# A change to a kernel

A Trainium2 kernel in Tile. Each change is traced through the code before it is run; then its result is given, and at the end why.

## The inputs

The reference program's inputs, by name, type and shape:

~~~text
x: float32 [32, 128, 128]
cond_1024: float32 [32, 128]
L0_cond_weight: float32 [128, 128]
L0_attn_W_qkv: float32 [128, 3072]
L0_attn_W_out: float32 [1024, 128]
L0_cond2_W_f: float32 [128, 128]
L0_cond2_b_f: float32 [128]
L0_cond2_W_i: float32 [128, 128]
L0_cond2_b_i: float32 [128]
L0_cond2_W_h: float32 [128, 128]
L0_cond2_b_h: float32 [128]
L0_ffn_cn_w1: float32 [128, 128]
L0_ffn_cn_b1: float32 [128]
L0_ffn_cn_w2: float32 [128, 64]
L0_ffn_cn_b2: float32 [64]
L0_ffn_cn_w3: float32 [64, 32]
L0_ffn_cn_b3: float32 [32]
L0_ffn_cn_w4: float32 [32, 1]
L0_ffn_cn_b4: float32 [1]
L0_ffn_gc_w1: float32 [128, 64]
L0_ffn_gc_b1: float32 [64]
L0_ffn_gc_w2: float32 [64, 32]
L0_ffn_gc_b2: float32 [32]
L0_ffn_gc_w3: float32 [32, 1]
L0_ffn_gc_b3: float32 [1]
L0_ffn_adaptive_range: float32 [1]
L1_cond_gate_w: float32 [384, 4]
L1_cond_gate_b: float32 [4]
L1_cond_time_w: float32 [128, 8]
L1_cond_time_b: float32 [8]
L1_cond_ew1: float32 [4, 128, 512]
L1_cond_eb1: float32 [4, 512]
L1_cond_ew2: float32 [4, 512, 128]
L1_cond_eb2: float32 [4, 128]
L1_cond_sw1: float32 [128, 512]
L1_cond_sb1: float32 [512]
L1_cond_sw2: float32 [512, 128]
L1_cond_sb2: float32 [128]
L1_attn_Wq: float32 [128, 128]
L1_attn_bq: float32 [128]
L1_attn_Wk: float32 [128, 128]
L1_attn_bk: float32 [128]
L1_attn_Wv: float32 [128, 128]
L1_attn_bv: float32 [128]
L1_attn_gamma: float32 [128]
L1_attn_beta: float32 [128]
L1_cond2_base_layer: float32 [128, 128]
L1_cond2_w1: float32 [128, 128]
L1_cond2_b1: float32 [128]
L1_cond2_w2: float32 [128, 2048]
L1_cond2_b2: float32 [2048]
L1_cond2_ln_g: float32 [128]
L1_cond2_ln_b: float32 [128]
L1_ffn_slot_init: float32 [64, 128]
L1_ffn_w1: float32 [256, 64]
L1_ffn_b1: float32 [64]
L1_ffn_w2: float32 [64, 64]
L1_ffn_b2: float32 [64]
L1_ffn_tau: float32 [1]
L1_ffn_Wih: float32 [384, 128]
L1_ffn_Whh: float32 [384, 128]
L1_ffn_bih: float32 [384]
L1_ffn_bhh: float32 [384]
L1_ffn_wq: float32 [128, 32]
L1_ffn_bq: float32 [32]
L1_ffn_wk: float32 [128, 32]
L1_ffn_bk: float32 [32]
L1_ffn_wv: float32 [128, 128]
L1_ffn_bv: float32 [128]
L1_ffn_ln_g: float32 [128]
L1_ffn_ln_b: float32 [128]
L1_ffn_wvp: float32 [128, 128]
L1_ffn_bvp: float32 [128]
L1_ffn_wo: float32 [128, 128]
L1_ffn_bo: float32 [128]
~~~

## The kernel

This version passes the check below. Parts that the changes do not touch are left out, as marked.

~~~python
import math
from contextlib import ExitStack
import numpy as np
import concourse.bacc as bacc
import concourse.bass as bass
import concourse.tile as tile
from concourse import mybir
from concourse.bass_utils import run_bass_kernel_spmd
F32 = mybir.dt.float32
BF16 = mybir.dt.bfloat16
U32 = mybir.dt.uint32
I32 = mybir.dt.int32
AF = mybir.ActivationFunctionType
ALU = mybir.AluOpType
AX = mybir.AxisListType
P = 128
B = 32
S = 128
D = 128
NT = B * S
CB = 4
CH = CB * S
NCH = NT // CH
NEG = -1e30
IMM = -3.0e38
LH = S // 3
def _rows(a):
    a = np.asarray(a)
    out = np.zeros((P, a.shape[1]), np.float32)
    out[: a.shape[0]] = a
    return out
def _col(v):
    v = np.asarray(v)
    return v.reshape(v.shape[0], 1)
def _rep(v, n=P):
    v = np.asarray(v).reshape(1, -1)
    return np.broadcast_to(v, (n, v.shape[1]))
def _const_causal():
    q, k = np.arange(P)[:, None], np.arange(P)[None, :]
    return np.where(k <= q, 0.0, NEG).astype(np.float32)
def _const_twist():
    t = np.zeros((P, P), np.float32)
    for j in range(P):
        t[(j + 64) % P, j] = 1.0 if j < 32 or j >= 96 else -1.0
    return t
def _const_headmask():
    p, j = np.arange(P)[:, None] % 32 // 8, np.arange(4)[None, :]
    return np.where(p == j, 1.0 / math.sqrt(8.0), 0.0).astype(np.float32)
def _const_rankmask():
    p, j = np.arange(P)[:, None] // 8, np.arange(16)[None, :]
    return (p == j).astype(np.float32)
def _const_reset():
    r = np.ones((P, CH), np.float32)
    r[:, ::S] = 0.0
    return r
def _const_before():
    e, j = np.arange(4)[:, None], np.arange(4)[None, :]
    return np.broadcast_to((j < e).astype(np.float32).reshape(1, 16), (2 * CB, 16))
EW = 512 + 512 + 4 + 1 + S
# ... lines 60 to 72 left out
def _packs(i):
    g = lambda n: np.asarray(i[n])
    f = lambda n: g("L1_ffn_" + n)
    cond = g("cond_1024")
    c = lambda n: g("L1_cond_" + n)
    n0 = lambda n: g("L0_ffn_" + n)
    base = [
        ("ident", np.eye(P, dtype=np.float32)),
# ... lines 81 to 92 left out
        ("cn_b2", _col(np.tile(n0("cn_b2"), 2))),
        ("cn_b3", _col(np.tile(n0("cn_b3"), 2))),
# ... lines 95 to 109 left out
        ("f_b1", _col(np.tile(f("b1"), 2))),
# ... lines 111 to 123 left out
    mix = [
# ... lines 125 to 130 left out
        ("cn_w3", np.tile(n0("cn_w3"), (2, 1))),
        ("cn_w4", np.tile(np.broadcast_to(n0("cn_w4"), (32, P)), (2, 1))),
# ... lines 133 to 137 left out
    moe = [
# ... lines 139 to 142 left out
        ("before", _const_before()),
        ("experts", _rep(np.arange(4, dtype=np.float32), 2 * CB)),
        ("row0", 4.0 * np.arange(P, dtype=np.float32)[:, None]),
        ("sw1", c("sw1")),
# ... lines 147 to 159 left out
    ffn = [
        ("f_w1a", f("w1")[:D]),
        ("f_w1b", np.tile(f("w1")[D:], (1, 2))),
        ("f_w2", np.tile(f("w2"), (2, 1))),
# ... lines 164 to 177 left out
class Staggered:
    def __init__(self, *lags):
        self.lags, self.items, self.t = lags, [], 0
    def push(self, *stages):
        self.items.append(stages)
        self._step()
    def _step(self):
        for k, lag in enumerate(self.lags):
            n = self.t - lag
            if 0 <= n < len(self.items) and k < len(self.items[n]) and self.items[n][k]:
                self.items[n][k]()
        self.t += 1
    def flush(self):
        for _ in range(max(self.lags)):
            self._step()
def program(ctx, tc, out, xT, packs, where):
    nc = tc.nc
    pinned = []
    class Pinned:
        def __init__(self, engine):
            self.engine = engine
        def __getattr__(self, name):
            f = getattr(self.engine, name)
            def call(*args, **kwargs):
                ins = f(*args, **kwargs)
                return tc.keep_in_program_order(ins) if pinned else ins
            return call
    V, G, A, T = Pinned(nc.vector), nc.gpsimd, nc.scalar, Pinned(nc.tensor)
    wpool = ctx.enter_context(tc.tile_pool(name="weights", bufs=1))
    psum = ctx.enter_context(tc.tile_pool(name="psum", bufs=1, space=bass.MemoryType.PSUM))
    small = ctx.enter_context(tc.tile_pool(name="small", bufs=1))
    loaded = {}
    def load(name, pool, eng):
        ap = packs[name]
        t = pool.tile([P, ap.shape[1]], F32, tag="w_" + name, name="w_" + name)
        n = ap.shape[1]
        step = 2048
        for c0 in range(0, n, step):
            c1 = min(n, c0 + step)
            eng.dma_start(t[:, c0:c1], ap[:, c0:c1])
        loaded[name] = t
    def w(name):
        pack, rows, c0, n = where[name]
        return loaded[pack][:rows, c0 : c0 + n]
    RING = "AABBBCCC"
    turn = {"all": 0, "scores": 0}
    short = []
    def bank(tag):
        return psum.tile([P, 512], F32, tag="ps" + tag, name="ps", bufs=RING.count(tag))
    def ps():
        if short:
            return bank("C")
        turn["all"] += 1
        return bank(RING[(turn["all"] - 1) % 8])
    def ps_scores():
        turn["scores"] += 1
        return bank(RING[(turn["scores"] - 1) % 5])
    def mm(out_, lhsT, rhs, start=True, stop=True):
        T.matmul(out_, lhsT=lhsT, rhs=rhs, start=start, stop=stop)
    def inner(ap, n):
        return ap.unsqueeze(2).to_broadcast([ap.shape[0], ap.shape[1], n])
    def outer(ap, n):
        return ap.unsqueeze(1).to_broadcast([ap.shape[0], n, ap.shape[1]])
    def tt(eng, out_, a, b, op):
        eng.tensor_tensor(out_, a, b, op)
    X = wpool.tile([P, NT], F32, tag="X", name="X")
    load("base", wpool, nc.sync)
    for g in range(NCH):
        (nc.sync if g % 2 else nc.scalar).dma_start(X[:, bass.ts(g, CH)], xT[:, bass.ts(g, CH)])
    def col(g):
        return X[:, bass.ts(g, CH)]
    def b3(ap):
        return ap.rearrange("p (b s) -> p b s", s=S)
# ... lines 251 to 254 left out
    def stile(shape, name):
        return small.tile(shape, F32, tag=name, name=name)
    def rstd_of(var, shape, name, eps):
        t = stile(shape, name)
        V.tensor_scalar(t, var, eps, None, ALU.add)
        A.activation(t, t, AF.Sqrt)
        V.reciprocal(t, t)
        return t
# ... lines 263 to 282 left out
    def act(*args, **kwargs):
        return tc.keep_in_program_order(A.activation(*args, **kwargs))
    silu_c = stile([P, B], "silu_c")
    mpool = ctx.enter_context(tc.tile_pool(name="mixs", bufs=2))
    with (
        tc.tile_pool(name="a0w", bufs=1) as aw,
        tc.tile_pool(name="a0", bufs=2) as pool,
    ):
# ... lines 291 to 297 left out
        ident16 = wpool.tile([P, P], BF16, tag="ident16", name="ident16")
        V.tensor_copy(ident16, ident)
        causal16 = aw.tile([P, P], BF16, tag="causal16", name="causal16")
        V.tensor_copy(causal16, causal)
        zeros = wpool.tile([P, S], F32, tag="zeros", name="zeros")
        G.memset(zeros, 0.0)
        def const(name, src, scale):
            t = stile([P, 1], name)
            V.tensor_scalar(t, src, scale, None, ALU.mult)
            return t
# ... lines 308 to 312 left out
        def modulated(g):
            bs = slice(g * CB, (g + 1) * CB)
            xs = pool.tile([P, CH], F32, tag="xs", name="xs", bufs=1)
            tt(G, b3(xs), b3(col(g)), inner(ysT[:, bs], S), ALU.mult)
            p = ps()
            mm(p, w("cond_w"), xs)
            hTs[g] = pool.tile([P, CH], F32, tag="hT", name="hT")
            tt(V, b3(hTs[g]), b3(p), inner(dT[:, bs], S), ALU.mult)
        def projections(h):
            g, u = h // 2, h % 2
            qks[h], vs[h] = {}, {}
            def qk(i):
                c0 = (4 * u + i // 2) * P + (i % 2) * 1024
                p = ps()
                mm(p, w_qkv[:, c0 : c0 + P], hTs[g])
                t = pool.tile([P, CH], F32, tag="qk", name="qk", bufs=16)
                act(t, p, AF.Copy, scale=1.0 if i % 2 else 0.125)
                qks[h][i] = t
            def vv(b):
                c0 = 2048 + u * 512
                p = ps()
                mm(p, hTs[g][:, bass.ts(b, S)], w_qkv[:, c0 : c0 + 512])
                t = pool.tile([P, 8, 64], F32, tag="v", name="v", bufs=8)
                act(t, p.rearrange("p (h d) -> p h d", d=64), AF.Copy)
                vs[h][b] = t
            return [lambda i=i: qk(i) for i in range(8)] + [lambda b=b: vv(b) for b in range(4)]
        def unit(h, b):
            g = h // 2
            cs = bass.ts(b, S)
            at = {}
            if b == 0:
                oTs[h] = pool.tile([P, 4, CH], F32, tag="oT", name="oT")
            def scores():
# ... lines 346 to 352 left out
                s = pool.tile([P, 8, S], F32, tag="s_sb", name="s_sb", bufs=5)
                nm = pool.tile([P, 8], F32, tag="s_max", name="s_max", bufs=5)
# ... lines 355 to 359 left out
                sm = pool.tile([P, 8], F32, tag="s_sum", name="s_sum", bufs=5)
                half = pool.tile([P, 8, 64], F32, tag="s_half", name="s_half")
# ... lines 362 to 367 left out
            def turned():
                pT = pool.tile([P, 8, S], F32, tag="pT", name="pT", bufs=3)
                for par in range(2):
                    p = ps()
                    for i in range(4):
                        T.transpose(p[:, bass.ts(i, S)], at["s"][:, 4 * par + i, :], ident)
                    if par:
                        V.tensor_copy(pT[:, 4:8], b3(p))
                    else:
                        act(pT[:, 0:4], b3(p), AF.Copy)
                at["pT"] = pT
            def values():
                p = ps()
                for i in range(4):
                    for par in range(2):
                        mm(p[64 * par : 64 * par + 64, bass.ts(i, S)], vs[h][b][:, 2 * i + par, :], at["pT"][:, 4 * par + i, :])
                V.tensor_copy(oTs[h][:, :, cs], b3(p))
            def projected():
                u = h % 2
                p = ps()
                for m in range(4):
                    mm(p, w_out[:, bass.ts(4 * u + m, D)], oTs[h][:, m, :], start=(m == 0), stop=(m == 3))
                tt(V, col(g), col(g), p, ALU.add)
            return [scores, turned, values] + ([projected] if b == CB - 1 else [])
        Fs = {}
        def recurrence(g, three):
            bs = slice(g * CB, (g + 1) * CB)
            F = mpool.tile([P, CH], F32, tag="F", name="F", bufs=3)
            I, C, R = three
# ... lines 397 to 408 left out
            for k in range(2):
                V.reciprocal(R[:, bass.ts(k, CH // 2)], R[:, bass.ts(k, CH // 2)])
            yield
            tt(V, F, F, R, ALU.mult)
# ... lines 413 to 427 left out
        def twisted(g0, cyc, turned):
# ... lines 429 to 432 left out
            def first():
                at["h1"] = []
                for g in gs:
                    p = ps()
                    mm(p, w("cn_w1"), Fs[g])
                    h1 = mpool.tile([P, CH], F32, tag="h1", name="h1")
                    act(h1, p, AF.Gelu, bias=w("cn_b1"))
                    at["h1"].append(h1)
                if cyc == 0:
                    gct = mpool.tile([P, nb], F32, tag="gct", name="gct")
# ... lines 443 to 447 left out
                    at["g1"] = mpool.tile([64, nb], F32, tag="g1", name="g1")
                    act(at["g1"], p[:64, :nb], AF.Gelu, bias=w("gc_b1"))
            def second():
                p = ps()
                for k in range(2):
                    mm(p[64 * k : 64 * k + 64], w("cn_w2"), at["h1"][k])
                at["h2"] = mpool.tile([P, CH], F32, tag="h2", name="h2", bufs=1)
                act(at["h2"], p, AF.Gelu, bias=w("cn_b2"))
                if cyc == 0:
                    p = ps()
                    mm(p[:32, :nb], w("gc_w2"), at["g1"])
                    at["g2"] = mpool.tile([32, nb], F32, tag="g2", name="g2")
                    act(at["g2"], p[:32, :nb], AF.Gelu, bias=w("gc_b2"))
            def third():
# ... lines 462 to 465 left out
                at["h3"] = mpool.tile([64, CH], F32, tag="h3", name="h3", bufs=1)
                act(at["h3"], p[:64], AF.Gelu, bias=w("cn_b3"))
                if cyc == 0:
                    p = ps()
                    mm(p[:, :nb], w("gc_w3"), at["g2"])
                    tg = mpool.tile([P, nb], F32, tag="tg", name="tg")
                    act(tg, p[:, :nb], AF.Tanh, bias=hb3, scale=0.5)
                    cBs[g0] = mpool.tile([P, nb], F32, tag="cB", name="cB")
                    V.tensor_scalar(cBs[g0], tg, ar7, 0.1, ALU.mult, ALU.add)
            def fourth():
# ... lines 476 to 479 left out
                for k, g in enumerate(gs):
                    th = mpool.tile([P, CH], F32, tag="th", name="th")
# ... lines 482 to 484 left out
                    F, TF = Fs[g], turned[k]
                    if cyc == 0:
                        p = ps()
                        mm(p, w("twist"), F)
                        TF = p
                    if cyc < 2:
                        v = mpool.tile([P, CH], F32, tag="h1", name="v")
                        tt(G, v, th, F, ALU.mult)
                    tt(V, th, th, TF, ALU.mult)
                    tt(G if k else V, F, F, th, ALU.add)
                    if cyc < 2:
                        tt(V if cyc == 0 else G, turned[k], TF, v, ALU.subtract)
                    if cyc == 2:
                        tt(G, col(g), col(g), Fs[g], ALU.add)
# ... lines 499 to 501 left out
        def routed(g0):
            nb = 2 * CB
            bs = slice(g0 * CB, g0 * CB + nb)
            def rt(shape, name, dt=F32):
                return mpool.tile(shape, dt, tag="r_" + name, name="r_" + name, bufs=1)
            seg = rt([P, 3, nb], "seg")
            x3 = X[:, g0 * CH : (g0 + 2) * CH].rearrange("p (b s) -> p b s", s=S)
            for k, (s0, s1) in enumerate(((0, LH), (LH, 2 * LH), (2 * LH, S))):
                V.tensor_reduce(seg[:, k, :], x3[:, :, s0:s1], AX.X, ALU.add)
# ... lines 511 to 553 left out
            hotx = rt([nb, 2, 4], "hotx")
            tt(V, hotx, hot, outer(w("experts"), 2), ALU.mult)
            V.tensor_reduce(pick[:, 0:2], hotx, AX.X, ALU.add)
            tt(V, hotx, hot, outer(gl, 2), ALU.mult)
# ... lines 558 to 564 left out
            rows = small.tile([P, 2, nb], U32, tag=f"rows{g0}", name="rows")
# ... lines 566 to 579 left out
                    V,
                    xab[:, k].rearrange("p b r -> p r b"),
                    p[:, bass.ts(k, 256)].rearrange("p (r b) -> p r b", b=B),
                    inner(w("a_b2")[:, 8 * k : 8 * k + 8], B),
                    ALU.add,
                )
            p = ps()
            for k in range(2):
                T.transpose(
                    p[:, bass.ts(k, P)], xab[:, 1, 16 * k : 16 * k + 16, :].rearrange("p b r -> p (b r)"), ident
                )
            V.tensor_copy(xbT, p[:, :256].rearrange("p (k d) -> p k d", d=P))
            smean = stile([P, 1], "smean")
            V.tensor_reduce(smean, w("f_slotT"), AX.X, ALU.add)
            V.tensor_scalar(smean, smean, 1.0 / NS, None, ALU.mult)
            p = ps()
            mm(p[:, 0:1], w("f_w1b"), smean)
            tt(V, cb1, p[:, 0:1], w("f_b1"), ALU.add)
            V.tensor_scalar(itau, w("f_tau"), -1.0, None, ALU.mult)
            tt(V, itau, itau, w("f_tau"), ALU.max)
            V.tensor_scalar(itau, itau, 0.1, None, ALU.add)
            V.reciprocal(itau, itau)
            V.tensor_scalar(b2t, w("f_b2"), itau, None, ALU.mult)
            tt(V, bg, w("f_bih"), w("f_bhh"), ALU.add)
            V.tensor_scalar(bg, bg, 0.5, None, ALU.mult)
            p = ps()
            mm(p[:, :NS], w("f_whh")[:, 2 * P : 3 * P], w("f_slotT"))
            V.tensor_scalar(ghn, p[:, :NS], w("f_bhh")[:, 2:3], 0.5, ALU.add, ALU.mult)
            p = ps()
            mm(p[:, :P], w("f_wvpT"), w("f_wo"))
            V.tensor_copy(wvo, p[:, :P])
            bx = stile([P, P], "cw2")
            V.tensor_scalar(bx, ones, w("f_bvp"), None, ALU.mult)
            p = ps()
            mm(p[:, :P], bx, w("f_wo"))
            tt(V, bvo, p[:, :P], w("f_bo"), ALU.add)
        NS = 64
        xab = stile([P, 2, B, 8], "xab")
        xbT = stile([P, 2, P], "xbT")
        cb1 = stile([P, 1], "cb1")
        itau = stile([P, 1], "itau")
        b2t = stile([P, NS], "b2t")
        bg = stile([P, 3], "bg")
        ghn = stile([P, NS], "ghn")
        wvo = stile([P, P], "wvo")
        bvo = stile([P, P], "bvo")
        cBs = {}
        NH = 2 * NCH
        modulated(0)
        for piece in projections(0):
            piece()
        pipe = Staggered(0, 3, 4, 5)
        turned = {}
        running = []
        for h in range(NH + 1):
            pieces = projections(h + 1) if h + 1 < NH else []
            for b in range(CB):
                if h < NH:
                    pipe.push(*unit(h, b))
                else:
                    pipe.push()
                for gen in list(running):
                    if next(gen, gen) is gen:
                        running.remove(gen)
                if b == 1 and 3 <= h < NH and h % 2 == 1:
                    gen = recurrence((h - 3) // 2, [pool.tile([P, CH], F32, tag="rec%d" % i, name="rec", bufs=1) for i in range(3)])
                    next(gen)
                    running.append(gen)
                if b == 0 and h % 2 == 0 and h + 2 < NH:
                    modulated(h // 2 + 1)
                work = []
                k = h - 6
                if b == 2 and k >= 0 and k % 4 < 3:
                    if k % 4 == 0:
                        turned = [pool.tile([P, CH], F32, tag="tw%d" % i, name="tw", bufs=1) for i in range(2)]
                    work = twisted(2 * (k // 4), k % 4, turned)
                    if h == NH:
                        prepared()
                if b == 3 and 0 <= k < NH - 6 and k % 4 == 2:
                    running.append(routed(2 * (k // 4)))
                for i in range(4):
                    if work:
                        work[i]()
                    if i < 3 and pieces:
                        pieces[3 * b + i]()
        pipe.push()
    with tc.tile_pool(name="l1", bufs=1) as pool:
        hmask = w("hmask")
        V1 = []
        for i in range(2 * CB):
            v = pool.tile([P, 16, 32], F32, tag=f"v{i}", name="v1")
            G.memset(v[:, :, 8:32], 0.0)
            G.memset(v[:, :, 8:9], 1.0)
            V1.append(v)
        XMs, Rs, MVs, prep = {}, {}, {}, {}
        short.append(True)
        def experts(g):
            xm = XMs[g] = pool.tile([P, CH], F32, tag="xm", name="xm", bufs=3)
            rows, wB = picks[g - g % 2]
            at = {}
            def shared(k):
                p = bank("B")
                mm(p, w("sw1")[:, bass.ts(k, P)], col(g))
                hid = pool.tile([P, CH], F32, tag="he", name="hid", bufs=5)
                act(hid, p, AF.Gelu_apprx_tanh, bias=w("sb1")[:, k : k + 1])
                if k == 0:
                    at["p"] = bank("A")
                mm(at["p"], w("sw2")[:, bass.ts(k, D)], hid, start=(k == 0), stop=(k == 3))
                if k == 3:
                    act(xm, at["p"], AF.Identity, bias=w("sb2"))
            def chosen(i):
                b, r = i // 2, i % 2
                k = g % 2 * CB + b
                cs = bass.ts(b, S)
                if i % 4 == 0:
                    at["y"] = bank("A")
                y = at["y"][:, bass.ts(i % 4, S)]
                ew = pool.tile([P, EW], F32, tag="ew", name="ew", bufs=5)
                G.indirect_dma_start(ew, None, table, bass.IndirectOffsetOnAxis(ap=rows[:, r, k : k + 1], axis=0))
                p = bank("B")
                for j in range(4):
                    mm(p[:, bass.ts(j, S)], ew[:, bass.ts(j, P)], col(g)[:, cs])
                he = pool.tile([P, 4, S], F32, tag="he", name="he", bufs=5)
                for j in range(4):
                    act(he[:, j, :], p[:, bass.ts(j, S)], AF.Gelu_apprx_tanh, bias=ew[:, 1024 + j : 1025 + j])
                for j in range(4):
                    mm(y, ew[:, 512 + j * P : 512 + (j + 1) * P], he[:, j, :], start=(j == 0), stop=(j == 3))
                t = pool.tile([P, S], F32, tag="ye", name="ye", bufs=3)
                V.scalar_tensor_tensor(t, y, ew[:, 1028:1029], ew[:, 1029:EW], ALU.add, ALU.mult)
                V.scalar_tensor_tensor(xm[:, cs], t, wB[:, r, k : k + 1], xm[:, cs], ALU.mult, ALU.add)
            return [lambda k=k: shared(k) for k in range(4)] + [lambda i=i: chosen(i) for i in range(8)]
        def attention_inputs(g):
            xm = XMs[g]
            p = ps()
            mm(p, w("wq"), xm)
            qT = pool.tile([P, CH], F32, tag="qT", name="qT", bufs=2)
            act(qT, p, AF.Relu, bias=w("bq"))
            p = ps()
            mm(p, w("wk"), xm)
            kT = pool.tile([P, CH], F32, tag="kT", name="kT", bufs=2)
            act(kT, p, AF.Relu, bias=w("bk"))
            vf = mpool.tile([P, CB, D], F32, tag="h3", name="vf", bufs=1)
            qm = pool.tile([P, CB], F32, tag="qm", name="qm", bufs=2)
            for k in range(2):
                p = ps()
                p3 = p[:, : 2 * (D + 1)].rearrange("p (b d) -> p b d", d=D + 1)
                for e in range(2):
                    mm(p3[:, e], xm[:, bass.ts(2 * k + e, S)], w("wv"))
                tt(V, vf[:, 2 * k : 2 * k + 2], p3[:, :, 0:D], outer(w("bv"), 2), ALU.add)
                V.tensor_scalar(qm[:, 2 * k : 2 * k + 2], p3[:, :, D], 0.0, None, ALU.not_equal)
            for b in range(CB):
                act(V1[g % 2 * CB + b][:, :, 0:8], vf[:, b].rearrange("p (h d) -> p h d", d=8), AF.Relu)
            p = ps()
            mm(p, ones, xm)
            mask = mpool.tile([P, CB, S], F32, tag="h3", name="mask", bufs=1)
            V.tensor_scalar(mask, b3(p), 0.0, NEG, ALU.is_equal, ALU.mult)
            mask16 = pool.tile([P, CB, S], BF16, tag="mask16", name="mask16", bufs=2)
            tt(G, mask16, mask, outer(causal, CB), ALU.add)
            p = ps()
            for b in range(CB):
                T.transpose(p[:, bass.ts(b, S)], xm[:, bass.ts(b, S)], ident)
            R = Rs[g] = pool.tile([P, CB, D], F32, tag="R", name="R", bufs=2)
            act(R, b3(p), AF.Copy)
            MVs[g] = pool.tile([P, CB, 2], F32, tag="mv", name="mv", bufs=2)
            prep[g] = qT, kT, mask16, qm
        def attention(g, b):
            cs = bass.ts(b, S)
            qT, kT, mask16, qm = prep[g]
            at = {}
            def masks(hg):
                if hg == 0:
                    at["km"] = pool.tile([P, 4, S], F32, tag="km", name="km")
                    tt(G, at["km"], outer(kT[:, cs], 4), inner(hmask, S), ALU.mult)
                    at["p"] = []
                p = ps_scores()
                mm(p, ident16, outer(mask16[:, b], 4), stop=False)
                at["p"].append(p)
            def scores():
                for hg in range(4):
                    r = slice(32 * hg, 32 * hg + 32)
                    mm(at["p"][hg], qT[r, cs], at["km"][r].rearrange("p j s -> p (j s)"), start=False)
            def highest(hg):
                if hg == 0:
                    at["nm"] = pool.tile([P, 16], F32, tag="s1max", name="s1max", bufs=2)
                V.tensor_reduce(at["nm"][:, bass.ts(hg, 4)], b3(at["p"][hg]), AX.X, ALU.max, negate=True)
            def weights(hg):
                if hg == 0:
                    at["s"] = pool.tile([P, 16, S], F32, tag="s1", name="s1", bufs=2)
                for j in range(4):
                    h = 4 * hg + j
                    act(at["s"][:, h, :], at["p"][hg][:, bass.ts(j, S)], AF.Exp, bias=at["nm"][:, h : h + 1])
            def turned(hg):
                p = at["t", hg] = ps()
                for j in range(4):
                    T.transpose(p[:, bass.ts(j, S)], at["s"][:, 4 * hg + j, :], ident)
            def kept(hg):
                if hg == 0:
                    at["pT"] = pool.tile([P, 16, S], F32, tag="p1T", name="p1T", bufs=2)
                p = at["t", hg]
                if hg % 2:
                    act(at["pT"][:, bass.ts(hg, 4)], b3(p), AF.Copy)
                else:
                    V.tensor_copy(at["pT"][:, bass.ts(hg, 4)], b3(p))
            def values():
                p = at["v"] = ps()
                for hg in range(4):
                    for j in range(4):
                        h = 4 * hg + j
                        mm(p[32 * j : 32 * j + 32, bass.ts(hg, S)], V1[g % 2 * CB + b][:, h, :], at["pT"][:, h, :])
            def valued():
                oS = mpool.tile([P, 4, S], F32, tag="th", name="oS")
                act(oS, b3(at["v"]), AF.Copy)
                at["o"] = oS
            def normed():
                p = ps()
                for hg in range(4):
                    T.transpose(p[:, bass.ts(hg, P)], at["o"][:, hg, :], ident)
                po = p.rearrange("p (h d) -> p h d", d=32)
                r = pool.tile([P, 16], F32, tag="rsum1", name="rsum1", bufs=2)
                V.reciprocal(r, po[:, :, 8])
                V.tensor_scalar(r, r, qm[:, b : b + 1], None, ALU.mult)
                o = pool.tile([P, 16, 8], F32, tag="o1", name="o1", bufs=2)
                tt(V, o, po[:, :, 0:8], inner(r, 8), ALU.mult)
                Rb = Rs[g][:, b, :]
                tt(G, Rb, Rb, o.rearrange("p h d -> p (h d)"), ALU.add)
            return dict(
                masks=masks, scores=scores, highest=highest, weights=weights, turned=turned, kept=kept,
                values=values, valued=valued, normed=normed,
            )
        def root_of(var, name, eps):
            shape = [P, var.shape[1]]
            v, y, t = (pool.tile(shape, F32, tag=name + k, name=name, bufs=2) for k in "vyt")
            V.tensor_scalar(v, var, eps, None, ALU.add)
            V.tensor_scalar(t.bitcast(I32), v.bitcast(I32), 1, None, ALU.arith_shift_right)
            V.tensor_scalar(y.bitcast(I32), t.bitcast(I32), -1.0, float(0x5F3759DF), ALU.mult, ALU.add)
            for _ in range(3):
                tt(V, t, y, y, ALU.mult)
                V.scalar_tensor_tensor(t, t, -0.5, v, ALU.mult, ALU.mult)
                V.scalar_tensor_tensor(y, t, 1.5, y, ALU.add, ALU.mult)
            return y
        XCs, XNs, HSs, ALs, SIs, RZs, SNs, TKs, Ys, ATs = ({} for _ in range(10))
        W4 = CB * NS
        def s4(ap):
            return ap.rearrange("p (b s) -> p b s", s=NS)
        def after_attention(g):
            R, mv = Rs[g], MVs[g]
            for b in range(CB):
                st = pool.tile([P, 6], F32, tag="st", name="st", bufs=2)
                V.bn_stats(st, R[:, b, :])
                V.bn_aggr(mv[:, b, :], st)
            rs = root_of(mv[:, :, 1], "rs", 1e-8)
            nm = pool.tile([P, CB], F32, tag="nmr", name="nmr", bufs=2)
            V.scalar_tensor_tensor(nm, mv[:, :, 0], -1.0, rs, ALU.mult, ALU.mult)
            yield
            for b in range(CB):
                act(R[:, b, :], R[:, b, :], AF.Identity, scale=rs[:, b : b + 1], bias=nm[:, b : b + 1])
            yield
            p = ps()
            for b in range(CB):
                T.transpose(p[:, bass.ts(b, S)], R[:, b, :], ident)
            V.scalar_tensor_tensor(col(g), p, w("gamma"), col(g), ALU.mult, ALU.add)
            yield
            k = g // 4
            p = ps()
            mm(p, xab[:, 0, 16 * k : 16 * k + 16, :].rearrange("p b r -> p (b r)"), col(g))
            um = mpool.tile([P, CH], F32, tag="h1", name="um")
            u0 = CB * (g % 4)
            tt(V, b3(um), b3(p), inner(w("umask")[:, u0 : u0 + CB], S), ALU.mult)
            yield
            p = ps()
            mm(p, w("a_base"), col(g), stop=False)
            mm(p, xbT[:, k, :], um, start=False)
            xc = XCs[g] = mpool.tile([P, CH], F32, tag="F", name="xc", bufs=3)
            tt(V, xc, col(g), p, ALU.add)
            yield
            if g % 2:
                HSs[g // 2] = ps()
                for k in range(2):
                    mm(HSs[g // 2][NS * k : NS * k + NS], w("f_w1a"), XCs[g - 1 + k])
            xn = XNs[g] = pool.tile([P, CB, D + 1], F32, tag="xn", name="xn", bufs=2)
            G.memset(xn[:, :, D : D + 1], 1.0)
            p = ps()
            for b in range(CB):
                T.transpose(p[:, bass.ts(b, S)], xc[:, bass.ts(b, S)], ident)
            act(xn[:, :, 0:D], b3(p), AF.Copy)
        def hidden(r):
            p = HSs[r]
            HSs[r] = mpool.tile([P, CH], F32, tag="h2", name="hs", bufs=1)
            act(HSs[r], p, AF.Gelu, bias=cb1)
        def routes_top(g):
            e = slice(g % 2 * NS, g % 2 * NS + NS)
            hs = HSs[g // 2]
            p = ps()
            for b in range(CB):
                mm(p[:, bass.ts(b, NS)], hs[e, bass.ts(b, S)], w("f_w2")[e])
            lg = pool.tile([P, CB, NS], F32, tag="lg", name="lg", bufs=2)
            p3 = p[:, : CB * NS].rearrange("p (b s) -> p b s", s=NS)
            V.scalar_tensor_tensor(lg, p3, itau, outer(b2t, CB), ALU.mult, ALU.add)
            m8 = pool.tile([P, CB, 8], F32, tag="m8", name="m8", bufs=2)
            mr = pool.tile([P, CB, NS], F32, tag="mr", name="mr", bufs=2)
            ALs[g] = lg, mr
            for b in range(CB):
                V.max(m8[:, b, :], lg[:, b, :])
                V.match_replace(mr[:, b, :], m8[:, b, :], lg[:, b, :], IMM)
            tt(V, mr, mr, lg, ALU.not_equal)
            tt(V, lg, lg, m8[:, :, 0:1].to_broadcast([P, CB, NS]), ALU.subtract)
        def routes_exp(r):
            for g in (2 * r, 2 * r + 1):
                lg, mr = ALs[g]
                act(lg, lg, AF.Exp)
        def routes(g):
            lg, mr = ALs[g]
            tt(V, lg, lg, mr, ALU.mult)
            sm = pool.tile([P, CB], F32, tag="smr", name="smr")
            V.tensor_reduce(sm, lg, AX.X, ALU.add)
            V.reciprocal(sm, sm)
            al = pool.tile([P, CB, NS], F32, tag="al", name="al", bufs=2)
            tt(V, al, lg, inner(sm, NS), ALU.mult)
            yield
            xn = XNs[g]
            p = ps()
            for q in range(2):
                for e in range(2):
                    b = 2 * q + e
                    mm(p[64 * e : 64 * e + 64, q * (D + 1) : (q + 1) * (D + 1)], al[:, b, :], xn[:, b, :])
            p3 = p[:, : 2 * (D + 1)].rearrange("p (q d) -> p q d", d=D + 1)
            rd = pool.tile([P, 2], F32, tag="rd", name="rd")
            V.tensor_scalar(rd, p3[:, :, D], 1e-8, None, ALU.add)
            V.reciprocal(rd, rd)
            si = pool.tile([P, 2, D], F32, tag="si", name="si")
# ... lines 910 to 913 left out
            alT = ATs[g] = pool.tile([P, 2, S], F32, tag="alT", name="alT", bufs=2)
# ... lines 915 to 919 left out
            siT = SIs[g] = pool.tile([P, W4], F32, tag="siT", name="siT", bufs=2)
            act(siT, p[:, :W4], AF.Copy)
        def slots_new(g):
# ... lines 923 to 928 left out
            rz = pool.tile([P, 2, W4], F32, tag="rz", name="rz", bufs=2)
# ... lines 930 to 936 left out
            n = pool.tile([P, W4], F32, tag="n", name="n", bufs=2)
# ... lines 938 to 942 left out
            sn = SNs[g] = pool.tile([P, W4], F32, tag="sn", name="sn", bufs=2)
# ... lines 944 to 947 left out
            for k, (wt, bt) in enumerate((("f_wq", "f_bq"), ("f_wk", "f_bk"))):
                mm(p[:32, bass.ts(k, W4)], w(wt), sn)
                t = pool.tile([32, W4], F32, tag=wt, name="slot_qk")
                act(t, p[:32, bass.ts(k, W4)], AF.Identity, bias=w(bt))
                qk.append(t)
            p = ps()
            for b in range(CB):
                mm(p[:64, bass.ts(b, D)], sn[:, bass.ts(b, NS)], w("f_wv"))
            sv = pool.tile([64, CB, D], F32, tag="svs", name="svs", bufs=2)
# ... lines 957 to 964 left out
            p3 = p[:, : 2 * NS].rearrange("p (q s) -> p q s", s=NS)
            m = pool.tile([P, 2], F32, tag="sl_max", name="sl_max", bufs=2)
            V.tensor_reduce(m, p3, AX.X, ALU.max)
            s = pool.tile([P, 2, NS], F32, tag="sl_s", name="sl_s", bufs=2)
            tt(V, s, p3, inner(m, NS), ALU.subtract)
            TKs[g] = s, m, sv
        def slots_exp(r):
            for g in (2 * r, 2 * r + 1):
                act(TKs[g][0], TKs[g][0], AF.Exp, scale=float(32 ** -0.5))
        def slots_told(g):
            s, m, sv = TKs[g]
            sn = SNs[g]
            V.tensor_reduce(m, s, AX.X, ALU.add)
            V.reciprocal(m, m)
            tt(V, s, s, inner(m, NS), ALU.mult)
            yield
            p = ps()
            for q in range(2):
                T.transpose(p[:64, bass.ts(q, P)], s[:, q, :], ident)
            pT = pool.tile([64, 2, P], F32, tag="sl_pT", name="sl_pT")
            act(pT, p[:64, : 2 * P].rearrange("p (q s) -> p q s", s=P), AF.Copy)
            yield
            p = ps()
            for q in range(2):
                qs = bass.ts(q, D)
                mm(p[:, qs], sn[:, bass.ts(q, P)], ident, stop=False)
                for e in range(2):
                    es = slice(64 * e, 64 * e + 64)
                    mm(p[es, qs], pT[:, q, es], sv[:, 2 * q + e, :], start=False)
            y = Ys[g] = pool.tile([P, 2, D], F32, tag="y", name="y", bufs=2)
            act(y, p[:, : 2 * D].rearrange("p (q d) -> p q d", d=D), AF.Copy)
            yield
            mv = pool.tile([P, 2, 2], F32, tag="ymv", name="ymv", bufs=2)
            for q in range(2):
                st = pool.tile([P, 6], F32, tag="st", name="st", bufs=2)
                V.bn_stats(st, y[:, q, :])
                V.bn_aggr(mv[:, q, :], st)
            rs = root_of(mv[:, :, 1], "rsy", 1e-5)
            for q in range(2):
                V.tensor_scalar(y[:, q, :], y[:, q, :], mv[:, q, 0:1], rs[:, q : q + 1], ALU.subtract, ALU.mult)
            yield
            p = ps()
            for q in range(2):
                T.transpose(p[:, bass.ts(q, P)], y[:, q, :], ident)
            ot = mpool.tile([P, CB, D], F32, tag="h1", name="ot")
            p4 = ps()
            for b in range(CB):
                T.transpose(p4[:, bass.ts(b, S)], col(g)[:, bass.ts(b, S)], ident)
            act(ot, b3(p4), AF.Copy)
            yT = pool.tile([P, 2 * P], F32, tag="yT", name="yT")
            act(yT, p[:, : 2 * P], AF.Identity, scale=w("f_ln_g"), bias=w("f_ln_b"))
            yield
            p = ps()
            for q in range(2):
                mm(p[:, bass.ts(q, D)], yT[:, bass.ts(q, P)], wvo)
            sv = pool.tile([P, 2, D], F32, tag="sv", name="sv")
            tt(V, sv, p[:, : 2 * D].rearrange("p (q d) -> p q d", d=D), outer(bvo, 2), ALU.add)
            yield
            two = [ps(), ps()]
            for q in range(2):
                for e in range(2):
                    es = slice(64 * e, 64 * e + 64)
                    mm(two[e][:, bass.ts(q, D)], ATs[g][es, q, :], sv[es, q, :])
            for e in range(2):
                o3 = ot.rearrange("p (q e) d -> p q e d", e=2)[:, :, e, :]
                t3 = two[e][:, : 2 * D].rearrange("p (q d) -> p q d", d=D)
                tt(V, o3, o3, t3, ALU.add)
            nc.sync.dma_start(out[g * CB : (g + 1) * CB].rearrange("b s d -> s b d"), ot)
        def beta_added(g):
            G.tensor_scalar(col(g), col(g), w("beta"), None, ALU.add)
        def last_recurrence():
            three = [pool.tile([P, CH], F32, tag=t, name="rec", bufs=2) for t in ("qT", "kT", "R")]
            return recurrence(NCH - 1, three)
        TURN, NP = 24 + 2 * CB, NCH // 2
        END = TURN * NP
        plan = {}
        def at(i, f, *args):
            plan.setdefault(i, []).append((f, args))
        at(2, last_recurrence)
        for cyc in range(3):
            for k in range(4):
                at(7 + 6 * cyc, lambda cyc=cyc, k=k: twisted_steps(cyc)[k]())
        at(24, routed, NCH - 4)
        at(26, routed, NCH - 2)
        steps_of, last_turned = {}, []
        def twisted_steps(cyc):
            if cyc == 0 and cyc not in steps_of:
                t = pool.tile([P, 16, S], F32, tag="s1", name="tw", bufs=2).rearrange("p h s -> p (h s)")
                last_turned.extend([t[:, 0:CH], t[:, CH : 2 * CH]])
            if cyc not in steps_of:
                steps_of[cyc] = twisted(NCH - 2, cyc, last_turned)
            return steps_of[cyc]
        for r in range(NP):
            a, c = 2 * r, 2 * r + 1
            t = TURN * r
            at(t + 13, attention_inputs, a)
            at(t + 24, beta_added, a)
            at(t + 24, beta_added, c)
            t += TURN
            at(t + 0, after_attention, a)
            at(t + 2, after_attention, c)
            at(t + 8, hidden, r)
            at(t + 9, routes_top, a)
            at(t + 10, routes_top, c)
            at(t + 13, routes_exp, r)
            at(t + 14, routes, a)
            at(t + 15, routes, c)
            at(t + 18, slots_new, a)
            at(t + 19, slots_new, c)
            at(t + 25, slots_exp, r)
            t += 26 if r == NP - 2 else TURN + 5
            at(t, slots_told, a)
            at(t + (1 if r == NP - 2 else 2), slots_told, c)
        line = []
        def advance(item=None, between=None):
            line.append(item)
            w1, t1, v1, n1 = (line[-k] if k <= len(line) else None for k in (2, 3, 4, 5))
            def do(it, name, *args):
                if it:
                    it[name](*args)
            pinned.append(True)
            do(item, "masks", 0)
            do(w1, "highest", 0)
            do(w1, "highest", 1)
            do(t1, "turned", 0)
            do(w1, "weights", 0)
            do(t1, "kept", 0)
            do(t1, "turned", 1)
            do(t1, "turned", 2)
            do(w1, "highest", 2)
            do(t1, "kept", 1)
            do(w1, "weights", 1)
            do(t1, "kept", 2)
            if between:
                between()
            do(item, "masks", 1)
            do(t1, "turned", 3)
            do(w1, "highest", 3)
            do(v1, "values")
            do(item, "masks", 2)
            do(w1, "weights", 2)
            do(item, "masks", 3)
            do(v1, "valued")
            do(item, "scores")
            do(w1, "weights", 3)
            do(t1, "kept", 3)
            do(n1, "normed")
            pinned.pop()
        running = []
        def steps(i):
            for gen in list(running):
                if next(gen, gen) is gen:
                    running.remove(gen)
            for f, args in plan.get(i, []):
                gen = f(*args)
                if gen is not None and next(gen, gen) is not gen:
                    running.append(gen)
        for i in range(END + 2 * TURN):
            r, k = i // TURN, i % TURN
            if k < 3 and 1 <= r <= NP:
                advance()
            if k >= 24 and r < NP:
                b = k - 23
                advance(attention(2 * r + b // CB, b % CB) if b < 2 * CB else None, lambda: steps(i))
                if k == 24:
                    attention_inputs(2 * r + 1)
                continue
            if k == 0 and r < NP:
                pieces = experts(2 * r) + experts(2 * r + 1)
            if k < 24 and r < NP:
                pieces[k]()
            steps(i)
            if k == 23 and r < NP:
                advance(attention(2 * r, 0))
def build(inputs):
    nc = bacc.Bacc("TRN2", target_bir_lowering=False, num_devices=1)
    x = np.asarray(inputs["x"])
    arrays = {"in_xT": np.ascontiguousarray(x.transpose(2, 0, 1).reshape(D, NT))}
    where = {}
    for pack, parts in _packs(inputs).items():
        c0 = 0
        cols = []
        for name, a in parts:
            where[name] = (pack, a.shape[0], c0, a.shape[1])
            c0 += a.shape[1]
            cols.append(_rows(a))
        arrays["in_" + pack] = np.concatenate(cols, axis=1)
    args = {
        n: nc.dram_tensor(n, a.shape, mybir.dt.from_np(a.dtype), kind="ExternalInput").ap() for n, a in arrays.items()
    }
    out = nc.dram_tensor("out_x", (B, S, D), F32, kind="ExternalOutput").ap()
    with tile.TileContext(nc) as tc, ExitStack() as ctx:
        packs = {n[3:]: ap for n, ap in args.items() if n != "in_xT"}
        program(ctx, tc, out, args["in_xT"], packs, where)
    return nc, arrays
def kernel(**inputs):
    nc, arrays = build(inputs)
    r = run_bass_kernel_spmd(nc, [arrays], core_ids=[0])
    return r.results[0]["out_x"]
~~~

## The check

Each version is built for the chip and then run in the instruction-level simulator with its race detector on. The run must end, and the outputs must be finite and agree with the reference within bounds. A version can fail by a data race, a semaphore race, a deadlock, NaN or inf, wrong values, a read of memory that it has not written, or a refusal by the build. The simulator fills memory that was never written with NaN and refuses most reads of bytes that still belong to an earlier tile. Tile gives a tile its slot at its first write; tiles of one tag take their slots in the order in which the code first writes them, while other ready work may be reordered; a deadlock over slots is found when the kernel is built.

## Change 1, to the kernel above

~~~diff
--- before.py
+++ after.py
@@ -677,11 +677,15 @@
             xm = XMs[g] = pool.tile([P, CH], F32, tag="xm", name="xm", bufs=3)
             rows, wB = picks[g - g % 2]
             at = {}
-            def shared(k):
+            def shared_in(k):
                 p = bank("B")
                 mm(p, w("sw1")[:, bass.ts(k, P)], col(g))
-                hid = pool.tile([P, CH], F32, tag="he", name="hid", bufs=5)
+                hid = at["hid", k] = pool.tile([P, CH], F32, tag="he", name="hid", bufs=5)
                 act(hid, p, AF.Gelu_apprx_tanh, bias=w("sb1")[:, k : k + 1])
+            def shared(k):
+                if k:
+                    shared_in(k)
+                hid = at["hid", k]
                 if k == 0:
                     at["p"] = bank("A")
                 mm(at["p"], w("sw2")[:, bass.ts(k, D)], hid, start=(k == 0), stop=(k == 3))
@@ -707,7 +711,7 @@
                 t = pool.tile([P, S], F32, tag="ye", name="ye", bufs=3)
                 V.scalar_tensor_tensor(t, y, ew[:, 1028:1029], ew[:, 1029:EW], ALU.add, ALU.mult)
                 V.scalar_tensor_tensor(xm[:, cs], t, wB[:, r, k : k + 1], xm[:, cs], ALU.mult, ALU.add)
-            return [lambda k=k: shared(k) for k in range(4)] + [lambda i=i: chosen(i) for i in range(8)]
+            return [lambda: shared_in(0)] + [lambda k=k: shared(k) for k in range(4)] + [lambda i=i: chosen(i) for i in range(8)]
         def attention_inputs(g):
             xm = XMs[g]
             p = ps()
@@ -790,11 +794,12 @@
                 oS = mpool.tile([P, 4, S], F32, tag="th", name="oS")
                 act(oS, b3(at["v"]), AF.Copy)
                 at["o"] = oS
-            def normed():
-                p = ps()
+            def back():
+                p = at["n"] = ps()
                 for hg in range(4):
                     T.transpose(p[:, bass.ts(hg, P)], at["o"][:, hg, :], ident)
-                po = p.rearrange("p (h d) -> p h d", d=32)
+            def normed():
+                po = at["n"].rearrange("p (h d) -> p h d", d=32)
                 r = pool.tile([P, 16], F32, tag="rsum1", name="rsum1", bufs=2)
                 V.reciprocal(r, po[:, :, 8])
                 V.tensor_scalar(r, r, qm[:, b : b + 1], None, ALU.mult)
@@ -804,7 +809,7 @@
                 tt(G, Rb, Rb, o.rearrange("p h d -> p (h d)"), ALU.add)
             return dict(
                 masks=masks, scores=scores, highest=highest, weights=weights, turned=turned, kept=kept,
-                values=values, valued=valued, normed=normed,
+                values=values, valued=valued, back=back, normed=normed,
             )
         def root_of(var, name, eps):
             shape = [P, var.shape[1]]
@@ -1062,7 +1067,7 @@
             at(t + 24, beta_added, c)
             t += TURN
             at(t + 0, after_attention, a)
-            at(t + 2, after_attention, c)
+            at(t + 3, after_attention, c)
             at(t + 8, hidden, r)
             at(t + 9, routes_top, a)
             at(t + 10, routes_top, c)
@@ -1076,9 +1081,11 @@
             at(t, slots_told, a)
             at(t + (1 if r == NP - 2 else 2), slots_told, c)
         line = []
-        def advance(item=None, between=None):
+        def advance(item=None, between=()):
             line.append(item)
-            w1, t1, v1, n1 = (line[-k] if k <= len(line) else None for k in (2, 3, 4, 5))
+            w1, t1, v1, b1, n1 = (line[-k] if k <= len(line) else None for k in (2, 3, 4, 5, 6))
+            if len(line) > 2 and not line[-3]:
+                n1 = None
             def do(it, name, *args):
                 if it:
                     it[name](*args)
@@ -1090,13 +1097,14 @@
             do(w1, "weights", 0)
             do(t1, "kept", 0)
             do(t1, "turned", 1)
+            do(n1, "normed")
             do(t1, "turned", 2)
             do(w1, "highest", 2)
             do(t1, "kept", 1)
             do(w1, "weights", 1)
             do(t1, "kept", 2)
-            if between:
-                between()
+            for f in between:
+                f()
             do(item, "masks", 1)
             do(t1, "turned", 3)
             do(w1, "highest", 3)
@@ -1108,7 +1116,9 @@
             do(item, "scores")
             do(w1, "weights", 3)
             do(t1, "kept", 3)
-            do(n1, "normed")
+            do(b1, "back")
+            if not w1:
+                do(b1, "normed")
             pinned.pop()
         running = []
         def steps(i):
@@ -1121,21 +1131,25 @@
                     running.append(gen)
         for i in range(END + 2 * TURN):
             r, k = i // TURN, i % TURN
+            if r < NP and k == 0:
+                pieces = [experts(2 * r), experts(2 * r + 1)]
+            if r < NP and k in (0, 12):
+                piece = iter(pieces[k // 12])
+                next(piece)()
             if k < 3 and 1 <= r <= NP:
                 advance()
             if k >= 24 and r < NP:
                 b = k - 23
-                advance(attention(2 * r + b // CB, b % CB) if b < 2 * CB else None, lambda: steps(i))
+                between = [lambda: steps(i)]
                 if k == 24:
-                    attention_inputs(2 * r + 1)
+                    between.append(lambda: attention_inputs(2 * r + 1))
+                advance(attention(2 * r + b // CB, b % CB) if b < 2 * CB else None, between)
                 continue
-            if k == 0 and r < NP:
-                pieces = experts(2 * r) + experts(2 * r + 1)
-            if k < 24 and r < NP:
-                pieces[k]()
+            if r < NP:
+                if k == 23:
+                    advance(attention(2 * r, 0))
+                next(piece)()
             steps(i)
-            if k == 23 and r < NP:
-                advance(attention(2 * r, 0))
 def build(inputs):
     nc = bacc.Bacc("TRN2", target_bir_lowering=False, num_devices=1)
     x = np.asarray(inputs["x"])
~~~

### Trace

1. Hunks in order.
 - `experts`: `shared` is split. `shared_in(k)` takes `bank("B")` and a tag `he` tile, kept as `at["hid", k]`. `shared(k)` calls it for k > 0 and then accumulates into the `bank("A")` tile.
 - The return list grows from 12 to 13 entries.
 - `normed` is split into `back` (ps tile, four transposes, `at["n"]`) and `normed` (reads it). The dict gains `back`.
 - `after_attention(c)` moves from t+2 to t+3.
 - `advance`: `between` becomes a sequence; `b1 = line[-5]`, `n1 = line[-6]`, with a mask on `line[-3]`; `normed` sits between `turned(1)` and `turned(2)`; `back` comes last.
 - Main loop: pieces are per chunk with an iterator; `shared_in(0)` runs before the k = 0 advance; `attention_inputs(2r+1)` goes inside `between`; at k = 23 `advance(attention(2 * r, 0))` now precedes `next(piece)()`.

2. Do the 13 entries fit the trips? NCH = 8, NP = 4, TURN = 32. At k = 0 `next(piece)()` runs `shared_in(0)`, then k = 0..11 run the other 12. At k = 12 the second list starts the same way, and k = 12..23 run its 12. So k = 16..23 are `chosen(0)`..`chosen(7)` of the odd chunk, and `at["hid", 0]` is written before `shared(0)` reads it. Counts close.

3. Is each item normed exactly once, after `back`? One turn pushes items 0..7, then four Nones (k = 31, 0, 1, 2).
 - Position 4: `back` of item 0. Position 5: `normed` of item 0, `back` of item 1.
 - Position 8: `normed` 3, `back` 4.
 - Position 9: `line[-3]` is item 7, so `normed` 4 runs; then `back` 5, and w1 is None, so `normed` 5.
 - Position 10: `line[-3]` is None, so n1 is dropped; `back` and `normed` of 6. Position 11: the same for 7.
 - Position 12: `line[-6]` is item 7, but `line[-3]` is None, so it is not repeated.
 The `not line[-3]` mask closes this.

4. Does `after_attention` see finished rows? Items 0..3 are normed by k = 31, and chunk a starts at k = 0. Item 7 is normed at k = 2, and chunk c starts at k = 3. Its six parts run at t+3..t+8. The last sets `HSs[g // 2]`. `hidden` is planned at t+8, and `steps` runs the generators before the plan, so the tile exists under its name.

5. Can the longer-held `at["n"]` exhaust tag C (3 slots, since `short` is set)? At the end of an advance the live tiles are `t3`, `v` and `n`. In the next one, `turned(0)` takes the slot freed by `valued` and `turned(1)` the one freed by `kept(3)`; `normed` then frees `n` before `turned(2)`. `oS` has two slots: `valued` writes the second, then `back` reads the first. No cycle here.

6. Is `attention_inputs(2r+1)` legal inside `between`? At k = 24 `XMs[2r+1]` was completed by the k = 23 piece. `kept(2)` lies before `between`, so no `turned` tile is held across it. `qT`, `kT`, `mask16` and `R` have two slots, and `prep[2r+1]` is first read at item 4. Closed.

7. Is the early `shared_in(0)` a slot problem? At k = 0 its bank B tile may need a score tile of item 7, whose last `weights` ran at k = 31, earlier in code. Closed.

8. Now the swap at k = 23. Which banks does the advance take? w1 and older entries are None, so only `masks(0..3)` and `scores` run. Each `masks` calls `ps_scores()`, which draws from AABBB cyclically. One item takes four, so start offsets move by 32 mod 5 = 2 per turn: s, s+2, s+4, s+1 for r = 0..3. Counting only printed callers, s = 0. Part of `unit`'s scores is left out, so s is kept general.
 The four tiles are: offset 0 AABB, 1 ABBB, 2 BBBA, 3 BBAA, 4 BAAB. They stay live until `weights` reads them in the advance at k = 24.

9. What does `chosen(7)`, now after them, need? It needs `p = bank("B")`. Tag B has `RING.count("B")` = 3 slots. With offset 1 or 2, items' masks hold all three B slots. The fourth B tile, `p`, then waits for the first score tile's release, whose last reader is a `weights` activation at k = 24.
 Can that activation go first? It is issued through `act`, which is `tc.keep_in_program_order(A.activation(...))`. `chosen(7)` issues its four `he` activations through the same `act`, earlier in code, and they read `p`. So: `p`'s matmul waits for the slot, the slot waits for `weights`, `weights` waits behind the `he` activations, and those wait for `p`. That is a closed ring.
 Four of the five residues occur over r = 0..3, so at least one of offsets 1 and 2 is met whatever s is. With s = 0, both occur (r = 1 and r = 3).

10. Is turn 0 already caught with s = 0? The masks are A, A, B, B. `at["y"]`, taken by `chosen(4)` at k = 20, holds one of two A slots until `chosen(7)` has written and read its last quarter. `masks(0)` takes the other. `masks(1)` waits for `y`. `masks(2)` is a pinned PE matmul (`pinned` is non-empty inside `advance`) and stays behind `masks(1)`. `chosen(7)`'s `p` comes after the `masks(2)` and `masks(3)` tiles in tag B order, so it waits too. Yet `y` can only be released through `chosen(7)`. A second ring, on the first turn.

11. Did the earlier order have this ring? There `pieces[k]()` ran before the k = 23 advance, so `p` and `y` were released before any score tile needed their slots, and no expert piece lay between `masks` and `weights`. The swap creates the dependency.

12. Weighing. Item bookkeeping, renamed tiles, the shifted plan entry and the moved inputs all close. The swapped order at k = 23 leaves a slot cycle over PSUM tags A and B with the ordered ScalarE and TensorE streams. It does not depend on data or timing, and slot cycles are detected at build time, before simulation. The expected outcome is a deadlock reported by the build.

Verdict before the run: it deadlocks (chance of passing: 4 in 100).

### Result

The version deadlocked.

~~~text
DeadlockException: Deadlock detected!
Tile xn_8454 (needed by I-8455, InstMemset from kernel.py::865) is waiting for a slot of tag 'xn' (without tag= or offset=, a tile's tag is its name) of pool 'l1' (bufs=2); all of that tag's slots are held by xn_6969, xn_7059.
Tile km_5951 (needed by I-5952, InstTensorTensor from kernel.py::242) is waiting for a slot of tag 'km' (without tag= or offset=, a tile's tag is its name) of pool 'l1' (bufs=1); all of that tag's slots are held by km_5916.
Tile ps_5920 (needed by I-5921, InstMatmult from kernel.py::202) is waiting for a slot of tag 'psA' of pool 'psum' (bufs=2); all of that tag's slots are held by ps_5852, ps_5918.
Tile ew_7035 (needed by I-7038, InstDMACopy from kernel.py::702) is waiting for a slot of tag 'ew' (without tag= or offset=, a tile's tag is its name) of pool 'l1' (bufs=5); all of that tag's slots are held by ew_5930, ew_6918, ew_6948, ew_6983, ew_7008.
If the tiles on a line above must be live at the same time, raise bufs= for their tag or give some of them another tag.
  line 1175, in kernel: nc, arrays = build(inputs)
  line 1170, in build: with tile.TileContext(nc) as tc, ExitStack() as ctx:
~~~

## Trying a fix

Step 10 found it: turn 0. The psA line names its ring: ps_5920 is the `masks(1)` tile, behind ps_5852, the `at["y"]` of `chosen(4)`, and ps_5918 of `masks(0)`. km_5951, ew_7035 and xn_8454 wait downstream. `next(piece)()` must precede the k = 23 advance.

~~~diff
--- before.py
+++ after.py
@@ -1147,7 +1147,7 @@
                 continue
             if r < NP:
+                next(piece)()
                 if k == 23:
                     advance(attention(2 * r, 0))
-                next(piece)()
             steps(i)
 def build(inputs):
~~~

`chosen(7)` now reads its B tile and `y` before the first score tile is asked for, so both rings of steps 9 and 10 open. `steps(23)` still follows the advance, with four score tiles live; its printed parts take tag C only, as steps at k = 24 and later already do beside score tiles. The remaining risk is a second fault in the longer-held `at["n"]` or the shifted `after_attention(c)`; their counts appear to close. Chance of passing: 88 in 100.

The patched version passed the check.

The run confirms that the build no longer deadlocks and that the outputs pass; the patched version was not run on a chip. The patch cures the fault for the check and gives up one part of the change: the k = 23 advance ahead of the expert piece. That advance still precedes `steps(23)`. The message prints no name for `chosen(7)`, but the ids fit the code: ps_5918 and ps_5920 follow km_5916, as `masks(0)` and `masks(1)` would, and ew_5930 comes after the last of the `masks` and `scores` instructions. The other hunks passed together, none tested alone.

## Why change 1 failed

The rule is in the section on the check and in the message: the first says that tiles of one tag are first written in code order, and the second shows that a tile waits while all slots of its tag are held. A piece that finishes an open tile can therefore not get its own tile if it stands behind tiles that wait for that open one, directly or through instructions kept in program order, as `masks(2)` does behind `masks(1)`. The original kernel was protected by its order: `pieces[k]()` stood before the k = 23 advance.

On a chip. The build stops while the instructions are being ordered, so no program exists and nothing reaches a chip.

The trace in hindsight. Step 10 decided it: the psA and psB ring through `y`, `masks(1)` and `chosen(7)`. Step 8's "s = 0" counted only printed callers, part of `unit` being left out; the ids fit offset 0 and the first turn without stating either. Step 9's ring through the `he` activations, for offsets 1 and 2, is not named by the message and was not run alone. The patched version lacks it too, since `chosen(7)` again precedes the masks. The pass also supports the closings of steps 2 to 7, whose lines that version keeps.

To carry over. When a change moves work that opens tiles ahead of a piece that must still open a tile of one of their tags, or finish one already open, count the slots per tag in code order of first writes, and follow the instructions kept in program order to see whether that piece can still get its own tile.
